# A change to a kernel

A Trainium2 kernel in raw Bass. Each change is traced through the code before it is run; then its result is given, and at the end why.

## The inputs

The reference program's inputs, by name, type and shape:

~~~text
L0_attn_x: float32 [2, 2048, 256]
L0_attn_Wq: float32 [256, 256]
L0_attn_bq: float32 [256]
L0_attn_Wk: float32 [256, 256]
L0_attn_bk: float32 [256]
L0_attn_Wv: float32 [256, 256]
L0_attn_bv: float32 [256]
L0_attn_Wo: float32 [256, 256]
L0_attn_bo: float32 [256]
L0_ffn_wqkv: float32 [2, 256, 1536]
L0_ffn_q_scale: float32 [2, 64]
L0_ffn_k_scale: float32 [2, 64]
L0_ffn_wo: float32 [2, 512, 256]
L0_ffn_ln_g: float32 [2, 256]
L0_ffn_ln_b: float32 [2, 256]
L0_ffn_w1: float32 [2, 256, 1364]
L0_ffn_b1: float32 [2, 1364]
L0_ffn_w2: float32 [2, 682, 256]
L0_ffn_b2: float32 [2, 256]
~~~

## The kernel

This version passes the check below. Parts that the changes do not touch are left out, as marked.

~~~python
from contextlib import ExitStack
import concourse.bass as bass
import numpy as np
from concourse import mybir
F32 = mybir.dt.float32
F32R = mybir.dt.float32r
ACT = mybir.ActivationFunctionType
ALU = mybir.AluOpType
AX = mybir.AxisListType
P = 128
B, T, C = 2, 2048, 256
NT = B * T // P
TB = T // P
H1, D1 = 16, 16
NH = B * H1
NC = C // P
# ... lines 17 to 24 left out
class Step:
    def __init__(self, t, tiles):
        self.t, self.tiles = t, tiles
    def exists(self, d):
        return 0 <= self.t + d < self.tiles
# ... lines 30 to 37 left out
    def slot(self, d, n=4):
# ... lines 39 to 50 left out
    return [Step(t, tiles) for t in range(first, last + 1)]
GROUP = 4
QKV_LEAD = 4
SPLIT_ROWS = 3 * D1
SCORE_ROWS = SPLIT_ROWS + 2
# ... lines 56 to 66 stand in the diff
        sem = nc.alloc_semaphore
        HD = D1 // 2
        w_sb = sb("wqkv1_sb", [P, NC, 3 * C])
        w_hi, w_lo = sb("wqkv1_hi", [P, NC, 3 * C], F32R), sb("wqkv1_lo", [P, NC, 3 * C], F32R)
        bias_sb = sb("bqkv1_sb", [P, 3 * C])
        bias_hi, bias_parts = sb("bqkv1_hi", [P, 3 * C], F32R), sb("bqkv1_parts", [P, 3 * C], F32R)
        two_ones = sb("two_ones", [P, P], F32R)
        cos_sb = sb("cos1_sb", [P, TB, HD])
# ... lines 75 to 81 left out
        xn = sb("xn0", [P, 4, C])
        xT_hi, xT_lo = sb("xT0_hi", [P, 2, C], F32R), sb("xT0_lo", [P, 2, C], F32R)
        qk = sb("qk0", [P, 2, 2 * C])
        qk_cos = sb("qk_cos", [P, 2, 2 * C])
        qk_sin = sb("qk_sin", [P, 2, 2 * C])
# ... lines 87 to 103 stand in the diff
        STORES = 8
        CHUNKS = (slice(0, 1), slice(1, 4), slice(4, TB), slice(TB, NT))
        FIRST_OF_CHUNK = {chunk.start: c for c, chunk in enumerate(CHUNKS)}
        x_tiles = ins["x"].rearrange("b (t p) c -> p b t c", p=P)
        steps = range(-QKV_LEAD, NT + 3)
        exists = lambda v: 0 <= v < NT
        block = ctx.enter_context(nc.Block())
        identity(nc, block, ident, ident_made)
        @block.sync
        def _(sp):
            for c, here in enumerate(CHUNKS):
                b = here.start // TB
# ... lines 116 to 134 stand in the diff
        def _(dve):
            nc.vector.memset(two_ones[:].bitcast(F32), 0.0).then_inc(ones_made, 1)
# ... lines 137 to 143 stand in the diff
                    dve.wait_ge(rstd_made, v + 1)
                    nc.vector.scalar_tensor_tensor(nmr[:, s:s + 1], mv[:, s, 0:1], -1.0, rstd[:, s:s + 1], ALU.mult, ALU.mult).then_inc(nmr_made, 1)
                if exists(t + 4):
                    v = t + 4
                    if v in FIRST_OF_CHUNK:
                        dve.wait_ge(x_loaded[FIRST_OF_CHUNK[v]], 16)
                    nc.vector.bn_stats(stats[:, v % 4, :], x_sb[:, v, :]).then_inc(stats_made, 1)
                if t == -1:
                    dve.wait_ge(w_rounded, 2)
                    nc.vector.tensor_tensor(w_lo[:], w_sb[:], w_hi[:], ALU.subtract)
                    nc.vector.tensor_tensor(bias_parts[SECOND:P], bias_sb[SECOND:P], bias_hi[SECOND:P], ALU.subtract).then_inc(w_split, 1)
# ... lines 155 to 186 stand in the diff
            pool.wait_ge(half_made, 1)
            for t in steps:
                if exists(t + 4):
                    v, s = t + 4, (t + 4) % 4
                    pool.wait_ge(mv_made, v + 1)
                    nc.gpsimd.tensor_scalar(var_eps[:, s:s + 1], mv[:, s, 1:2], EPS, None, ALU.add).then_inc(var_made, 1)
                    pool.wait_ge(var_made, v + 1)
                    nc.gpsimd.tensor_tensor(out=rstd[:, s:s + 1], in0=var_eps[:, s:s + 1], in1=minus_half[:], op=ALU.pow).then_inc(rstd_made, 1)
# ... lines 195 to 240 stand in the diff
            act.dma_start(bias_sb[:], ins["bqkv1"].partition_broadcast(P)).then_inc(bias_loaded, 16)
            act.dma_start(cos_sb[:], ins["cos1"].rearrange("(t p) d -> p t d", p=P)).then_inc(cos_loaded, 16)
            act.dma_start(sin_sb[:], ins["sin1"].rearrange("(t p) (s d) -> p t s d", p=P, s=2)).then_inc(sin_loaded, 16)
            for t in steps:
# ... lines 245 to 251 stand in the diff
                    nc.scalar.activation(xn[:, s], x_sb[:, t + 2, :], ACT.Identity, bias=nmr[:, s:s + 1], scale=rstd[:, s:s + 1]).then_inc(xn_made, 1)
                if t == -2:
                    act.wait_ge(weights_loaded, 16)
                    nc.scalar.copy(w_hi[:], w_sb[:]).then_inc(w_rounded, 1)
                    act.wait_ge(bias_loaded, 16)
                    nc.scalar.copy(bias_parts[0:SECOND], bias_sb[0:SECOND])
# ... lines 258 to 275 stand in the diff
PROBS = 3 * BLOCKS
VW = 32
HALF = 256
LEAD = 5
AHEAD = BLOCKS * (TB + LEAD) - 1
ROWS_STEP, OUT_STEP = TB - 3, 3
PIECES, PIECE = NH - 2, 576
def local_mask(nc, pool, mask_sb):
    mask_made = nc.alloc_semaphore("mask_made")
    nc.gpsimd.memset(mask_sb[:], 0.0).then_inc(mask_made, 1)
    pool.wait_ge(mask_made, 1)
    for keys in (slice(0, P), slice(2 * P, 3 * P)):
        nc.gpsimd.affine_select(out=mask_sb[:, keys], in_=mask_sb[:, keys], compare_op=ALU.is_ge, fill=NO_KEY,
# ... lines 289 to 304 stand in the diff
        o_raw = sb("o_raw", [P, 4, 4, D1 + 1])
        rsum, minus_ones = sb("rsum", [P, 4, 4]), sb("minus_ones", [P, 4, 4])
# ... lines 307 to 330 stand in the diff
            items = [("rows", 0)] + [("exp", 0, s, j) for s in range(LEAD) for j in range(BLOCKS)]
            for n, left in heads():
                for d, s in steps():
                    for j in range(BLOCKS):
                        if left >= d:
                            items.append(("exp", n + d, s, j))
                        if j == 2 and (d, s) == (0, ROWS_STEP) and left >= 1:
                            items.append(("rows", n + 1))
# ... lines 339 to 343 left out
        def _(sp):
            def load_rows(slot, n):
                sp.wait_ge(scores_freed, number["rows", n] + 1)
                for part in range(2):
                    row = q_stack[SPLIT_ROWS + part:SPLIT_ROWS + part + 1, slot, :].rearrange("a (t c) -> a t c", c=P)
                    sp.dma_start(row.bitcast(F32), m_rows[part * TB:(part + 1) * TB].bitcast(F32)).then_inc(rows_loaded[slot], 16)
            load_rows(0, 0)
# ... lines 351 to 359 stand in the diff
                if left > 1:
                    sp.wait_ge(raw_split, n + 1)
                    for part, tile in enumerate((raw_hi, raw_lo)):
                        sp.dma_start(pieces_dram[n, part], tile[:].bitcast(F32)).then_inc(raw_stored, 16)
                    sp.wait_ge(raw_stored, 32 * (n + 1))
        @block.gpsimd
        def _(pool):
            nc.gpsimd.memset(m_parts[:], 0.0).then_inc(consts_made, 1)
            nc.gpsimd.memset(v_ones[:], 0.0).then_inc(consts_made, 1)
            pool.wait_ge(consts_made, 2)
# ... lines 370 to 376 stand in the diff
                nc.gpsimd.tensor_copy(v_ones[:, slot, :, 0:D1], V1[:, n]).then_inc(v_made, 1)
            def write_output(n):
                pool.wait_ge(scores_freed, number["out", n] + 1)
                nc.gpsimd.tensor_tensor(out=rsum[:], in0=o_raw[:, :, :, D1], in1=minus_ones[:], op=ALU.pow).then_inc(rsum_made, 1)
                pool.wait_ge(rsum_made, n + 1)
                nc.gpsimd.tensor_tensor(out=QO[:, n // H1 * TB:(n // H1 + 1) * TB, n % H1].rearrange("p (j c) d -> p c j d", j=4), in0=o_raw[:, :, :, 0:D1],
                                        in1=rsum[:].unsqueeze(3).to_broadcast([P, 4, 4, D1]), op=ALU.mult).then_inc(o_made, 1)
            local_mask(nc, pool, mask_sb)
            split_max_and_v(0, 0)
            for n, left in heads():
                if left > 1:
# ... lines 388 to 390 left out
                    nc.gpsimd.tensor_tensor(out=raw_lo[:], in0=raw[:], in1=raw_hi[:], op=ALU.subtract).then_inc(raw_split, 1)
                if left > 0:
                    split_max_and_v((n + 1) % BODY, n + 1)
                write_output(n)
        @block.tensor
        def _(pe):
            def begin(item):
# ... lines 398 to 423 stand in the diff
            def weigh(r, s, half):
                if s == 0:
                    pe.wait_ge(v_made, r + 1)
                    if r:
                        pe.wait_ge(pv_copied, r)
                pe.wait_ge(scores_freed, number["exp", r, s, BLOCKS - 1] + 1)
                columns = slice(half * HALF, (half + 1) * HALF)
# ... lines 431 to 441 left out
            def output_item(r):
                pe.wait_ge(pv_copied, r + 1)
                out = begin(("out", r))
                for c in range(4):
                    last = nc.tensor.transpose(out[:, c * P:(c + 1) * P], o_stage[:, c * P:(c + 1) * P], ident[:])
                last.then_inc(scores_ready, 1)
            def step(r, d, s, left, first=False):
# ... lines 449 to 457 stand in the diff
                        weigh_earlier(r, d, s, 1, 0, left, first)
                    if j == 2 and (d, s) == (0, ROWS_STEP) and left >= 1:
# ... lines 460 to 471 stand in the diff
                for d, s in steps():
                    step(n, d, s, left)
        @block.scalar
        def _(act):
            def take(item):
                act.wait_ge(scores_ready, number[item] + 1)
                return scores[:, number[item] % BANKS1]
            def copy_rows(n):
                nc.scalar.copy(m_rows[:], take(("rows", n))[0:2 * TB, 0:P]).then_inc(scores_freed, 1)
            def copy_output(n):
# ... lines 482 to 484 left out
                nc.scalar.copy(o_raw[:], src.rearrange("p (c j d) -> p c j d", c=4, j=4)[:, :, :, 0:D1 + 1]).then_inc(scores_freed, 1)
            def exponentiate(r, s, j):
                src = take(("exp", r, s, j))
                at = BLOCKS * (TB * r + s) + j
                if j == 0 and at >= PROBS:
                    act.wait_ge(pv_done, TB * r + s - PROBS // BLOCKS + 1)
                nc.scalar.activation(probs[:, at % PROBS], src, ACT.Exp, scale=float(D1) ** -0.5).then_inc(scores_freed, 1)
# ... lines 492 to 495 left out
            for n, left in heads():
                for d, s in steps():
                    for j in range(BLOCKS):
                        if (d, s, j) == (1, 1, 1):
                            act.wait_ge(pv_done, TB * (n + 1))
                            nc.scalar.copy(o_stage[:], pv[:]).then_inc(pv_copied, 1)
                        if left >= d:
                            exponentiate(n + d, s, j)
                        if j == 2 and (d, s) == (0, ROWS_STEP) and left >= 1:
                            copy_rows(n + 1)
                        if j == 2 and (d, s) == (1, OUT_STEP):
# ... lines 507 to 522 stand in the diff
        sb = lambda n, s, d=F32: ctx.enter_context(nc.sbuf_tensor(n, s, d))
        ps = lambda n, s, d=F32: ctx.enter_context(nc.psum_tensor(n, s, d))
        sem = nc.alloc_semaphore
        w_sb = sb("wo1_sb", [P, NC, C])
# ... lines 527 to 536 left out
        psT = ps("psT2", [P, 4, 512])
# ... lines 538 to 542 left out
        STORES = (0, 6, 11, 14, TB)
# ... lines 544 to 546 left out
        def _(sp):
            sp.dma_start(w_sb[:], ins["wo1"].rearrange("(k p) n -> p k n", p=P)).then_inc(weights_loaded, 16)
            sp.dma_start(bias_sb[:], ins["bo1"].partition_broadcast(P)).then_inc(bias_loaded, 16)
            load_weights(sp)
            sp.wait_ge(x1_stored, 16 * (len(STORES) - 1))
# ... lines 552 to 586 left out
        def _(act):
            def normalise(dst, src, j, s):
                return nc.scalar.activation(dst, src, ACT.Identity, bias=nmr[:, j, s:s + 1], scale=rstd[:, j, s:s + 1])
            for st in OUT_STEPS:
# ... lines 591 to 596 left out
                if st.exists(-5):
                    act.wait_ge(nmr_made[1], st.t - 4)
                    normalise(x_sb[:, st.tile(-5), :], x1_sb[:, (st.t - 5) % 2, st.position(-5), :], 1, st.slot(-5))
                    done = st.t - 4
# ... lines 601 to 635 left out
INNER = H2 * D2
# ... lines 637 to 645 left out
BANKS = 8
PAIR = 2 * P
QKV = "kqv"
PLACES, LAYER_COLUMNS = {}, 0
# ... lines 650 to 669 left out
    return step.exists(d) and of_pair in (None, step.tile_of_pair(0))
# ... lines 671 to 691 left out
class Weights:
    def __init__(self, nc, ctx):
        sb = lambda n, s, d=F32: ctx.enter_context(nc.sbuf_tensor(n, s, d))
        sem = nc.alloc_semaphore
        both = lambda n, s: (sb(f"{n}_hi", s, F32R), sb(f"{n}_lo", s, F32R))
        self.wqkv = both("wqkv2", [P, 3, NC, INNER])
        self.wo = both("wo2", [P, INNER // P, C])
        self.w1 = both("w1", [P, NC, W1_CHUNKS * P])
        self.w2 = both("w2", [P, HC, C])
        self.qk_scale = sb("qk_scale_sb", [P, LAYERS, 2, D2])
        self.cos = sb("cos2_sb", [P, TB, 2, D2 // 2])
        self.sin = sb("sin2_sb", [P, TB, 2, D2 // 2])
        self.ln_g = sb("ln_g_sb", [P, LAYERS, NC])
        self.ln_b = sb("ln_b_sb", [P, LAYERS, NC])
        self.b1 = sb("b1_sb", [P, LAYERS, W1_CHUNKS])
        self.b1_dve = sb("b1_dve", [P, LAYERS, W1_CHUNKS])
        self.b2 = sb("b2_sb", [P, LAYERS, C])
        self.wqkv_loaded = [sem(f"wqkv2_arrived{a}") for a in range(3)]
        self.wo_loaded, self.w1_loaded, self.w2_loaded = (sem(f"{n}_arrived") for n in ("wo2", "w1", "w2"))
        self.loaded_act, self.loaded_dve, self.loaded_pool = (sem(f"loaded3_{x}") for x in ("act", "dve", "pool"))
    def load_split(self, sp, split_dram, tiles, loaded, name, l):
        at, n = PLACES[name]
        shape = tiles[0].shape[1:]
        for part, tile in enumerate(tiles):
# ... lines 716 to 728 left out
        for name, tile, loaded in (("qk_scale", self.qk_scale, self.loaded_dve), ("b2", self.b2, self.loaded_pool)):
            sp.dma_start(tile[:], ins[name].partition_broadcast(P)).then_inc(loaded, 16)
        for name, tile, loaded in (("ln_g", self.ln_g, self.loaded_act), ("ln_b", self.ln_b, self.loaded_act),
                                   ("b1", self.b1, self.loaded_act), ("b1", self.b1_dve, self.loaded_dve)):
# ... lines 733 to 738 left out
def feed_forward_phase(nc, weights, split_dram, x_sb, free_space, x1_dram, out, mask_sb, ident):
    with ExitStack() as ctx:
        sb = lambda n, s, d=F32: ctx.enter_context(nc.sbuf_tensor(n, s, d))
        sem = nc.alloc_semaphore
        (wqkv_hi, wqkv_lo), (wo_hi, wo_lo), (w1_hi, w1_lo), (w2_hi, w2_lo) = weights.wqkv, weights.wo, weights.w1, weights.w2
        qks_sb, cos_sb, sin_sb, b2_sb = weights.qk_scale, weights.cos, weights.sin, weights.b2
        lng_sb, lnb_sb, b1_sb, b1_dve = weights.ln_g, weights.ln_b, weights.b1, weights.b1_dve
        def buffers_in(space):
            used = [0]
            def take(*shape):
                n = int(np.prod(shape))
                view = space[:, used[0]:used[0] + n]
                used[0] += n
                assert used[0] <= space.shape[1]
                names = "abcd"[:len(shape)]
                return view.rearrange(f"p ({' '.join(names)}) -> p {' '.join(names)}", **dict(zip(names, shape)))
# ... lines 755 to 761 left out
        xT_hi, xT_lo = sb("xT3_hi", [P, 2, 2 * P], F32R), sb("xT3_lo", [P, 2, 2 * P], F32R)
        carry_hi, carry_lo = sb("carry_hi", [P, 4, 1], F32R), sb("carry_lo", [P, 4, 1], F32R)
        squares = in_free(2, INNER)
        qk = in_free(2, INNER)
        qk_cos = in_free(2, INNER)
        qk_sin = in_free(2, INNER)
        qk_rot = squares
# ... lines 769 to 800 left out
        ps = [ctx.enter_context(nc.psum_tensor(f"bank{b}", [P, 512], F32)) for b in range(BANKS)]
# ... lines 802 to 813 left out
        qk_copied, scales_made, cos_table_made, sin_table_made = (sem(n) for n in ("qk3_copied", "scales_made", "cos_table_made", "sin_table_made"))
# ... lines 815 to 819 left out
        xT_rounded, oT_rounded, hT_rounded = sem("xT_rounded"), sem("oT_rounded"), sem("hT_rounded")
# ... lines 821 to 865 left out
        def _(pool):
# ... lines 867 to 877 left out
            for st in STEPS:
# ... lines 879 to 902 left out
                if st.exists(hidden_stage(st)):
                    for j in range(3):
                        piece, rows = pieces_of(st)[j]
# ... lines 906 to 923 left out
        def _(pe):
# ... lines 925 to 936 left out
            def project(st, name, out):
                i = QKV.index(name)
                for k in range(NC):
                    for n, (x_part, w_part) in enumerate(((xT_hi, wqkv_hi), (xT_hi, wqkv_lo), (xT_lo, wqkv_hi))):
                        last = nc.tensor.matmul(out[:], x_part[:, st.slot(2, 2), k * P:(k + 1) * P], w_part[:, i, k],
                                                start=(k == 0 and n == 0), stop=(k == NC - 1 and n == 2))
                end(last, name)
# ... lines 944 to 952 left out
            for st in STEPS:
                t = st.t
                if st.exists(1):
# ... lines 956 to 959 left out
                    for both in ((0, 1), (2, 3)):
                        outs = [begin(f"S{j}", t + 1) for j in both]
                        for u in range(2):
                            for j, out in zip(both, outs):
                                h = PAIRS[j][u]
                                rows = slice(h % 2 * D2, (h % 2 + 1) * D2)
                                at = 2 * u * P + blocks[0] * P
# ... lines 967 to 1124 left out
        def _(dve):
# ... lines 1126 to 1135 left out
            def mask_and_maximum(st, j):
# ... lines 1137 to 1139 left out
                at = blocks[0] * P
# ... lines 1141 to 1162 left out
            for st in STEPS:
# ... lines 1164 to 1190 left out
                if st.exists(0):
                    half = hn[:, st.tile_of_pair(0)]
# ... lines 1193 to 1233 left out
                if st.exists(2):
                    dve.wait_ge(rot_made, t + 3)
                    dve.wait_ge(sin_rnorm_made, 4 * (t + 2) + 3)
                    nc.vector.tensor_tensor(qk_rot[:, 1].rearrange("p (h d) -> p h d", d=D2), qk_cos[:, 1].rearrange("p (h d) -> p h d", d=D2),
                                            rnorm[:, st.slot(2, 2), 1].unsqueeze(2).to_broadcast([P, H2, D2]), ALU.mult).then_inc(rotary_done, 1)
                if st.exists(1):
                    dve.wait_ge(oT_rounded, t + 2)
                    nc.vector.tensor_tensor(oT_lo[:].rearrange("p c t -> p (c t)"), bank("oT")[:], oT_hi[:].rearrange("p c t -> p (c t)"), ALU.subtract).then_inc(by_dve, 1)
                    if st.t == NT - 3:
                        dve.drain().then_inc(wqkv_free[2], 1)
                if st.exists(hidden_stage(st)):
                    layer = st.layer(hidden_stage(st))
                    for j, (piece, rows) in enumerate(pieces_of(st)):
                        dve.wait_ge(gate_made, 3 * (t - 1) + j + 1)
                        column = piece if piece < HW else 2 * HW
                        nc.vector.scalar_tensor_tensor(act_full[rows, j], bank(f"H{piece}")[rows, 0:PAIR], b1_dve[rows, layer, column:column + 1],
                                                       gate[rows, j], ALU.add, ALU.mult).then_inc(hidden_made, 1)
                    if st.t == NT:
                        dve.drain().then_inc(w1_free, 1)
                if st.exists(1):
                    src = item("Y", t + 1)
                    nc.vector.tensor_tensor(x_mid[:, st.slot(1)], src[:, 0:C], x_sb[:, st.tile(1), :], ALU.add).then_inc(x_mid_made, 1)
                    if st.t == NT - 2:
                        dve.drain().then_inc(wo_free, 1)
def program(nc, ins, out):
    with ExitStack() as ctx:
        hold = lambda c, n, s, d=F32: c.enter_context(nc.sbuf_tensor(n, s, d))
        x_sb = hold(ctx, "x_sb", [P, NT, C])
        ident = hold(ctx, "ident", [P, P])
        mask_sb = hold(ctx, "mask_sb", [P, 3 * P])
        x1_dram = nc.dram_tensor("x1_dram", (P, NT, C), F32).ap()
        qk_dram = nc.dram_tensor("qk_dram", (2, 2, NH, D1, T), F32).ap()
        split_dram = nc.dram_tensor("split_dram", (2, P, PIECES * PIECE), F32).ap()
        with ExitStack() as till_fed:
# ... lines 1268 to 1277 stand in the diff
            feed_forward_phase(nc, weights, split_dram, x_sb, free_space, x1_dram, out, mask_sb, ident)
def kernel(**inputs):
    import numpy as np
    import concourse.bacc as bacc
# ... lines 1282 to 1287 left out
    half = np.arange(0, D2, 2, dtype=f32)
# ... lines 1289 to 1327 left out
    ins = {k: nc.dram_tensor("in_" + k, v.shape, mybir.dt.from_np(v.dtype), kind="ExternalInput").ap()
# ... lines 1329 to 1333 left out
~~~

## The check

Each version is built for the chip and then run in the instruction-level simulator with its race detector on. The run must end, and the outputs must be finite and agree with the reference within bounds. A version can fail by a data race, a semaphore race, a deadlock, NaN or inf, wrong values, a read of memory that it has not written, or a refusal by the build. The simulator fills memory that was never written with NaN and refuses most reads of bytes that still belong to an earlier tile.

## Change 1, to the kernel above

~~~diff
--- before.py
+++ after.py
@@ -56,11 +56,49 @@
 SECOND = P // 2
 BODY = 3
 LOADS = 6
-def load_head(sp, qk_dram, stacks, n, row0, loaded):
-    for what, (stack, parts) in enumerate(zip(stacks, ((0, 1, 0), (0, 0, 1)))):
-        for i, part in enumerate(parts):
-            sp.dma_start(stack[row0 + i * D1:row0 + (i + 1) * D1, n % BODY, :].bitcast(F32), qk_dram[what, part, n]).then_inc(loaded[n % BODY], 16)
-def project_phase(nc, ins, x_sb, QO, V1, qk_dram, stacks, for_max_loaded, for_scores_loaded, ident):
+class Maxima:
+    def __init__(self, nc, ctx):
+        sb = lambda n, s, d=F32: ctx.enter_context(nc.sbuf_tensor(n, s, d))
+        sem = nc.alloc_semaphore
+        self.q_stack, self.k_stack = (sb(name, [P, BODY, T], F32R) for name in ("q_stack", "k_stack"))
+        self.mx = sb("mx", [P, BODY, TB, 2])
+        self.head_max = sb("head_max", [P, BODY, TB])
+        self.aux = ctx.enter_context(nc.psum_tensor("aux", [P, UNITS, 2, 512], F32))
+        self.for_max_loaded, self.for_scores_loaded = ([sem(f"{name}_loaded{slot}") for slot in range(BODY)] for name in ("for_max", "for_scores"))
+        self.max_in_psum, self.max_taken, self.maxima_taken = sem("max_in_psum"), sem("max_taken"), sem("maxima_taken")
+    def load_head(self, sp, qk_dram, n, row0, loaded):
+        for what, (stack, parts) in enumerate(((self.q_stack, (0, 1, 0)), (self.k_stack, (0, 0, 1)))):
+            for i, part in enumerate(parts):
+                sp.dma_start(stack[row0 + i * D1:row0 + (i + 1) * D1, n % BODY, :].bitcast(F32), qk_dram[what, part, n]).then_inc(loaded[n % BODY], 16)
+    def score(self, nc, pe, m, begun=None):
+        r, (tile, block_of_keys) = m // (BLOCKS * TB), divmod(m % (BLOCKS * TB), BLOCKS)
+        unit, half = divmod(m, 2)
+        if (tile, block_of_keys) == (0, 0):
+            pe.wait_ge(self.for_max_loaded[r % BODY], 16 * LOADS * (r // BODY + 1))
+        if half == 0 and unit >= UNITS:
+            pe.wait_ge(self.max_taken, unit - UNITS + 1)
+        rows = slice(SECOND, SECOND + SPLIT_ROWS)
+        last = nc.tensor.matmul(self.aux[:, unit % UNITS, half], self.q_stack[rows, r % BODY, tile * P:(tile + 1) * P],
+                                self.k_stack[rows, r % BODY, block_of_keys * 512:(block_of_keys + 1) * 512], start=True, stop=True)
+        if half == 1:
+            last.then_inc(self.max_in_psum, 1)
+        elif begun is not None:
+            last.then_inc(begun, 1)
+    def take(self, nc, dve, unit):
+        n, tile, half = unit // (2 * TB), unit // 2 % TB, unit % 2
+        dve.wait_ge(self.max_in_psum, unit + 1)
+        nc.vector.reduce_max(self.mx[:, n % BODY, tile, half:half + 1], self.aux[:, unit % UNITS].rearrange("p a k -> p (a k)"), AX.X).then_inc(self.max_taken, 1)
+        if n and unit % (2 * TB) == 0:
+            self.take_head(nc, dve, n - 1)
+    def take_head(self, nc, dve, n):
+        dve.wait_ge(self.max_taken, 2 * TB * (n + 1))
+        nc.vector.tensor_tensor(self.head_max[:, n % BODY], self.mx[:, n % BODY, :, 0], self.mx[:, n % BODY, :, 1], ALU.max).then_inc(self.maxima_taken, 1)
+FIRST_MAXIMA, MAXIMA_PER_STEP = 22, 3
+def maxima_at(t):
+    done = MAXIMA_PER_STEP * (t - FIRST_MAXIMA)
+    return range(done, done + MAXIMA_PER_STEP) if FIRST_MAXIMA <= t < NT + 3 else range(0)
+EARLY_MAXIMA = MAXIMA_PER_STEP * (NT + 3 - FIRST_MAXIMA)
+def project_phase(nc, ins, x_sb, QO, V1, qk_dram, maxima, ident):
     with ExitStack() as ctx:
         sb = lambda n, s, d=F32: ctx.enter_context(nc.sbuf_tensor(n, s, d))
         ps = lambda n, s, d=F32: ctx.enter_context(nc.psum_tensor(n, s, d))
@@ -87,17 +125,14 @@
         qk_rot = sb("qk_rot0", [P, 2, 2 * C])
         of_QO = QO[:].rearrange("p n h d -> p (n h d)")
         hiT, loT = (of_QO[:, part].rearrange("p (g c t) -> p g c t", g=2, c=4) for part in (slice(0, 8 * GROUP * P), slice(8 * GROUP * P, 16 * GROUP * P)))
-        psT = ps("psT0", [P, 2, 512])
-        psQK = ps("psQK0", [P, 2, 512])
-        psV = ps("psV0", [P, 2, 512])
-        psR = ps("psR0", [P, 2, 512])
+        psT, psQK, psV, psR = (ps(name, [P, 512]) for name in ("psT0", "psQK0", "psV0", "psR0"))
         x_loaded = [sem(f"x_loaded{c}") for c in range(4)]
         weights_loaded, bias_loaded, cos_loaded, sin_loaded = sem("w1_loaded"), sem("bias1_loaded"), sem("cos1_loaded"), sem("sin1_loaded")
         ident_made, half_made, ones_made, minus_ones_made = sem("ident_made"), sem("half0_made"), sem("ones1_made"), sem("minus_ones_made")
         w_rounded, w_split = sem("w1_rounded"), sem("w1_split")
         stats_made, mv_made, var_made, rstd_made, nmr_made = (sem(f"{n}0_made") for n in ("stats", "mv", "var", "rstd", "nmr"))
         xn_made, xT_in_psum, xT_rounded, xT_split = sem("xn0_made"), sem("xT0_in_psum"), sem("xT0_rounded"), sem("xT0_split")
-        proj_done, qk_copied, v_copied = sem("proj0_done"), sem("qk0_copied"), sem("v0_copied")
+        qk_done, v_done, qk_copied, v_copied = sem("qk0_done"), sem("v0_done"), sem("qk0_copied"), sem("v0_copied")
         cos_done, sin_done, rot_done = sem("cos0_done"), sem("sin0_done"), sem("rot0_done")
         qkT_in_psum, qkT_rounded, qkT_split = sem("qkT_in_psum"), sem("qkT_rounded"), sem("qkT_split")
         stored = [sem(f"qkT_stored{g}") for g in range(2)]
@@ -116,19 +151,21 @@
                 sp.dma_start(x_sb[:, here], x_tiles[:, b, here.start - b * TB:here.stop - b * TB]).then_inc(x_loaded[c], 16)
             for g in range(NT // GROUP):
                 b, tokens = g * GROUP // TB, slice(g * GROUP % TB * P, (g * GROUP % TB + GROUP) * P)
+                if g == TB // GROUP:
+                    for half in range(2):
+                        sp.wait_ge(stored[half], 16 * STORES * (g // 2))
+                    maxima.load_head(sp, qk_dram, 0, SECOND, maxima.for_max_loaded)
+                if g == TB // GROUP + 1:
+                    maxima.load_head(sp, qk_dram, 1, SECOND, maxima.for_max_loaded)
+                if g == TB // GROUP + 2:
+                    sp.wait_ge(minus_ones_made, 1)
+                    maxima.load_head(sp, qk_dram, 0, 0, maxima.for_scores_loaded)
                 sp.wait_ge(qkT_split, GROUP * (g + 1))
                 for part, tile in enumerate((hiT, loT)):
                     for c in range(4):
                         heads = slice(b * H1 + c % 2 * (H1 // 2), b * H1 + (c % 2 + 1) * (H1 // 2))
                         rows = qk_dram[c // 2, part, heads].rearrange("h d t -> (h d) t")
                         sp.dma_start(rows[:, tokens], tile[:, g % 2, c]).then_inc(stored[g % 2], 16)
-                if g == TB // GROUP:
-                    for half in range(2):
-                        sp.wait_ge(stored[half], 16 * STORES * (g // 2 + (half == 0)))
-                    load_head(sp, qk_dram, stacks, 0, SECOND, for_max_loaded)
-                    load_head(sp, qk_dram, stacks, 1, SECOND, for_max_loaded)
-                    sp.wait_ge(minus_ones_made, 1)
-                    load_head(sp, qk_dram, stacks, 0, 0, for_scores_loaded)
             for g in range(2):
                 sp.wait_ge(stored[g], 16 * STORES * (NT // GROUP // 2))
         @block.vector
@@ -137,7 +174,7 @@
             dve.wait_ge(ones_made, 1)
             for row in (0, SECOND):
                 nc.vector.memset(two_ones[row:row + 1].bitcast(F32), 1.0).then_inc(ones_made, 1)
-            nc.vector.memset(stacks[1][SECOND // 2:SECOND].bitcast(F32), -1.0).then_inc(minus_ones_made, 1)
+            nc.vector.memset(maxima.k_stack[SECOND // 2:SECOND].bitcast(F32), -1.0).then_inc(minus_ones_made, 1)
             for t in steps:
                 if exists(t + 3):
                     v, s = t + 3, (t + 3) % 4
@@ -155,32 +192,40 @@
                 if exists(t + 1):
                     s = (t + 1) % 2
                     dve.wait_ge(xT_rounded, t + 2)
-                    nc.vector.tensor_tensor(xT_lo[:, s], psT[:, s, 0:C], xT_hi[:, s], ALU.subtract).then_inc(xT_split, 1)
+                    nc.vector.tensor_tensor(xT_lo[:, s], psT[:, 0:C], xT_hi[:, s], ALU.subtract).then_inc(xT_split, 1)
+                for unit in maxima_at(t - 1)[2:]:
+                    maxima.take(nc, dve, unit)
                 if exists(t + 4):
                     dve.wait_ge(stats_made, t + 5)
                     nc.vector.bn_aggr(mv[:, (t + 4) % 4, :], stats[:, (t + 4) % 4, :]).then_inc(mv_made, 1)
-                if exists(t):
+                if exists(t) and t < FIRST_MAXIMA:
                     s = t % 2
                     if t == 0:
                         dve.wait_ge(cos_loaded, 16)
                     dve.wait_ge(qk_copied, t + 1)
                     if t >= 2:
                         dve.wait_ge(rot_done, t - 1)
-                    nc.vector.tensor_tensor(qk_cos[:, s].rearrange("p (h d) -> p h d", d=HD), psQK[:, s].rearrange("p (h d) -> p h d", d=HD),
+                    nc.vector.tensor_tensor(qk_cos[:, s].rearrange("p (h d) -> p h d", d=HD), qk[:, s].rearrange("p (h d) -> p h d", d=HD),
                                             cos_sb[:, t % TB, :].unsqueeze(1).to_broadcast([P, 4 * H1, HD]), ALU.mult).then_inc(cos_done, 1)
-                if exists(t - 1):
+                for unit in maxima_at(t)[0:1]:
+                    maxima.take(nc, dve, unit)
+                if exists(t - 1) and t - 1 < FIRST_MAXIMA:
                     s = (t - 1) % 2
                     dve.wait_ge(sin_done, t)
                     dve.wait_ge(cos_done, t)
                     nc.vector.tensor_tensor(qk_rot[:, s], qk_cos[:, s], qk_sin[:, s], ALU.add).then_inc(rot_done, 1)
+                for unit in maxima_at(t)[1:2]:
+                    maxima.take(nc, dve, unit)
                 if exists(t - 2):
                     v = t - 2
                     g, at = v // GROUP, v % GROUP
                     dve.wait_ge(qkT_rounded, v + 1)
                     if g >= 2 and at == 0:
                         dve.wait_ge(stored[g % 2], 16 * STORES * (g // 2))
-                    nc.vector.tensor_tensor(loT[:, g % 2, :, at * P:(at + 1) * P].bitcast(F32R), psR[:, v % 2].rearrange("p (c t) -> p c t", c=4),
+                    nc.vector.tensor_tensor(loT[:, g % 2, :, at * P:(at + 1) * P].bitcast(F32R), psR[:].rearrange("p (c t) -> p c t", c=4),
                                             hiT[:, g % 2, :, at * P:(at + 1) * P], ALU.subtract).then_inc(qkT_split, 1)
+            for unit in maxima_at(NT + 2)[2:]:
+                maxima.take(nc, dve, unit)
         @block.gpsimd
         def _(pool):
             nc.gpsimd.memset(minus_half[:], -0.5).then_inc(half_made, 1)
@@ -195,46 +240,69 @@
                 if exists(t):
                     if t == 0:
                         pool.wait_ge(sin_loaded, 16)
-                    pool.wait_ge(cos_done, t + 1)
+                    s = t % 2
+                    if t >= FIRST_MAXIMA:
+                        pool.wait_ge(qk_copied, t + 1)
+                        pool.wait_ge(rot_done, t - 1)
+                        nc.gpsimd.tensor_tensor(out=qk_cos[:, s].rearrange("p (h d) -> p h d", d=HD), in0=qk[:, s].rearrange("p (h d) -> p h d", d=HD),
+                                                in1=cos_sb[:, t % TB, :].unsqueeze(1).to_broadcast([P, 4 * H1, HD]), op=ALU.mult).then_inc(cos_done, 1)
+                    else:
+                        pool.wait_ge(cos_done, t + 1)
                     v = qk[:, t % 2].rearrange("p (h s d) -> p h s d", s=2, d=HD)
                     o = qk_sin[:, t % 2].rearrange("p (h s d) -> p h s d", s=2, d=HD)
                     for half in range(2):
                         sn = sin_sb[:, t % TB, half, :].unsqueeze(1).to_broadcast([P, 2 * H1, HD])
                         last = nc.gpsimd.tensor_tensor(out=o[:, :, half], in0=v[:, :, 1 - half], in1=sn, op=ALU.mult)
                     last.then_inc(sin_done, 1)
+                    if t >= FIRST_MAXIMA:
+                        pool.wait_ge(sin_done, t + 1)
+                        pool.wait_ge(cos_done, t + 1)
+                        pool.wait_ge(qkT_in_psum, t - 1)
+                        nc.gpsimd.tensor_tensor(out=qk_rot[:, s], in0=qk_cos[:, s], in1=qk_sin[:, s], op=ALU.add).then_inc(rot_done, 1)
         @block.tensor
         def _(pe):
             pe.wait_ge(ident_made, 2)
             pe.wait_ge(ones_made, 3)
+            def find_maxima(units):
+                for unit in units:
+                    for m in (2 * unit, 2 * unit + 1):
+                        maxima.score(nc, pe, m)
+            def project(s, out, columns):
+                nc.tensor.matmul(out, two_ones[:], bias_parts[:, columns], start=True, stop=False)
+                for k in range(NC):
+                    for n, (x_part, w_part) in enumerate(((xT_hi, w_hi), (xT_hi, w_lo), (xT_lo, w_hi))):
+                        last = nc.tensor.matmul(out, x_part[:, s, k * P:(k + 1) * P], w_part[:, k, columns], start=False, stop=(k == NC - 1 and n == 2))
+                return last
             for t in steps:
                 if exists(t + 1):
                     pe.wait_ge(xn_made, t + 2)
+                    if t + 1 >= 1:
+                        pe.wait_ge(xT_split, t + 1)
                     for k in range(NC):
-                        last = nc.tensor.transpose(psT[:, (t + 1) % 2, k * P:(k + 1) * P], xn[:, (t + 1) % 4, k * P:(k + 1) * P], ident[:])
+                        last = nc.tensor.transpose(psT[:, k * P:(k + 1) * P], xn[:, (t + 1) % 4, k * P:(k + 1) * P], ident[:])
                     last.then_inc(xT_in_psum, 1)
                 if exists(t):
-                    s = t % 2
                     if t == 0:
                         pe.wait_ge(w_split, 1)
                     pe.wait_ge(xT_split, t + 1)
-                    if t >= 2:
-                        pe.wait_ge(cos_done, t - 1)
-                        pe.wait_ge(v_copied, t - 1)
-                    for out, columns, done in ((psQK[:, s], slice(0, 2 * C), None), (psV[:, s, 0:C], slice(2 * C, 3 * C), proj_done)):
-                        nc.tensor.matmul(out, two_ones[:], bias_parts[:, columns], start=True, stop=False)
-                        for k in range(NC):
-                            for n, (x_part, w_part) in enumerate(((xT_hi, w_hi), (xT_hi, w_lo), (xT_lo, w_hi))):
-                                last = nc.tensor.matmul(out, x_part[:, s, k * P:(k + 1) * P], w_part[:, k, columns],
-                                                        start=False, stop=(k == NC - 1 and n == 2))
-                    last.then_inc(proj_done, 1)
+                    if t >= 1:
+                        pe.wait_ge(qk_copied, t)
+                    project(t % 2, psQK[:], slice(0, 2 * C)).then_inc(qk_done, 1)
+                find_maxima(maxima_at(t)[0:1])
+                if exists(t):
+                    if t >= 1:
+                        pe.wait_ge(v_copied, t)
+                    project(t % 2, psV[:, 0:C], slice(2 * C, 3 * C)).then_inc(v_done, 1)
+                find_maxima(maxima_at(t)[1:2])
                 if exists(t - 2):
                     v = t - 2
                     pe.wait_ge(rot_done, v + 1)
-                    if v >= 2:
-                        pe.wait_ge(qkT_split, v - 1)
+                    if v >= 1:
+                        pe.wait_ge(qkT_split, v)
                     for c in range(4):
-                        last = nc.tensor.transpose(psR[:, v % 2, c * P:(c + 1) * P], qk_rot[:, v % 2, c * P:(c + 1) * P], ident[:])
+                        last = nc.tensor.transpose(psR[:, c * P:(c + 1) * P], qk_rot[:, v % 2, c * P:(c + 1) * P], ident[:])
                     last.then_inc(qkT_in_psum, 1)
+                find_maxima(maxima_at(t)[2:])
         @block.scalar
         def _(act):
             act.dma_start(w_sb[:], ins["wqkv1"].rearrange("(k p) n -> p k n", p=P)).then_inc(weights_loaded, 16)
@@ -245,7 +313,7 @@
                 if exists(t + 1):
                     s = (t + 1) % 2
                     act.wait_ge(xT_in_psum, t + 2)
-                    nc.scalar.copy(xT_hi[:, s], psT[:, s, 0:C]).then_inc(xT_rounded, 1)
+                    nc.scalar.copy(xT_hi[:, s], psT[:, 0:C]).then_inc(xT_rounded, 1)
                 if exists(t + 2):
                     s = (t + 2) % 4
                     act.wait_ge(nmr_made, t + 3)
@@ -258,18 +326,20 @@
                     nc.scalar.copy(bias_hi[SECOND:P], bias_sb[SECOND:P]).then_inc(w_rounded, 1)
                 if exists(t):
                     b, s = t // TB, t % 2
-                    act.wait_ge(proj_done, t + 1)
+                    act.wait_ge(qk_done, t + 1)
                     if t >= 2:
                         act.wait_ge(sin_done, t - 1)
-                    nc.scalar.copy(qk[:, s], psQK[:, s]).then_inc(qk_copied, 1)
-                    nc.scalar.copy(V1[:, b * H1:(b + 1) * H1, t % TB, :], psV[:, s, 0:C].rearrange("p (h d) -> p h d", h=H1)).then_inc(v_copied, 1)
+                        act.wait_ge(cos_done, t - 1)
+                    nc.scalar.copy(qk[:, s], psQK[:]).then_inc(qk_copied, 1)
+                    act.wait_ge(v_done, t + 1)
+                    nc.scalar.copy(V1[:, b * H1:(b + 1) * H1, t % TB, :], psV[:, 0:C].rearrange("p (h d) -> p h d", h=H1)).then_inc(v_copied, 1)
                 if exists(t - 2):
                     v = t - 2
                     g, at = v // GROUP, v % GROUP
                     act.wait_ge(qkT_in_psum, v + 1)
                     if g >= 2 and at == 0:
                         act.wait_ge(stored[g % 2], 16 * STORES * (g // 2))
-                    nc.scalar.copy(hiT[:, g % 2, :, at * P:(at + 1) * P].bitcast(F32R), psR[:, v % 2].rearrange("p (c t) -> p c t", c=4)).then_inc(qkT_rounded, 1)
+                    nc.scalar.copy(hiT[:, g % 2, :, at * P:(at + 1) * P].bitcast(F32R), psR[:].rearrange("p (c t) -> p c t", c=4)).then_inc(qkT_rounded, 1)
 BLOCKS = T // 512
 BANKS1 = 3
 UNITS = 2
@@ -289,16 +359,14 @@
                                 base=0, pattern=[[1, P]], channel_multiplier=-1)
     nc.gpsimd.affine_select(out=mask_sb[:, P:2 * P], in_=mask_sb[:, P:2 * P], compare_op=ALU.is_ge, fill=NO_KEY,
                             base=0, pattern=[[-1, P]], channel_multiplier=1)
-def attention_phase(nc, raw_dram, split_dram, qk_dram, stacks, for_max_loaded, for_scores_loaded, QO, V1, mask_sb, ident):
+def attention_phase(nc, raw_dram, split_dram, qk_dram, maxima, QO, V1, mask_sb, ident):
     with ExitStack() as ctx:
         sb = lambda n, s, d=F32: ctx.enter_context(nc.sbuf_tensor(n, s, d))
         ps = lambda n, s, d=F32: ctx.enter_context(nc.psum_tensor(n, s, d))
         sem = nc.alloc_semaphore
-        q_stack, k_stack = stacks
+        q_stack, k_stack, head_max = maxima.q_stack, maxima.k_stack, maxima.head_max
         v_ones = sb("v_ones", [P, BODY, TB, VW])
         probs = sb("probs", [P, PROBS, 512])
-        mx = sb("mx", [P, BODY, TB, 2])
-        head_max = sb("head_max", [P, BODY, TB])
         m_parts = sb("m_parts", [P, P])
         m_rows = sb("m_rows", [2 * TB, P], F32R)
         o_stage = sb("o_stage", [P, 512])
@@ -307,24 +375,18 @@
         raw = sb("w_raw", [P, PIECE])
         raw_hi, raw_lo = sb("w_raw_hi", [P, PIECE], F32R), sb("w_raw_lo", [P, PIECE], F32R)
         scores = ps("scores", [P, BANKS1, 512])
-        aux = ps("aux", [P, UNITS, 2, 512])
         pv = ps("pv", [P, 512])
         consts_made, pool_step = sem("consts_made"), sem("pool_step")
         rows_loaded = [sem(f"rows_loaded{slot}") for slot in range(BODY)]
         head_begun = sem("head_begun")
         scores_ready, scores_freed = sem("scores_ready"), sem("scores_freed")
         pv_done, pv_copied, v_made = sem("pv_done"), sem("pv_copied"), sem("v_made")
-        max_in_psum, max_taken, maxima_taken = sem("max_in_psum"), sem("max_taken"), sem("maxima_taken")
         m_parts_made, rsum_made, o_made = sem("m_parts_made"), sem("rsum_made"), sem("o_made")
         raw_loaded, raw_rounded, raw_split, raw_stored = (sem(f"w_raw_{x}") for x in ("loaded", "rounded", "split", "stored"))
         pieces_dram = split_dram.rearrange("a p (n c) -> n a p c", c=PIECE)
         block = ctx.enter_context(nc.Block())
         def steps():
             return [(0, s) for s in range(LEAD, TB)] + [(1, s) for s in range(LEAD)]
-        def max_item(d, s, j):
-            a, local = divmod(BLOCKS * s + j + AHEAD, BLOCKS * TB)
-            return d + a, local // BLOCKS, local % BLOCKS
-        FIRST_ROWS = TB * 2 + 4
         def heads():
             return [(n, min(NH - 1 - n, 2)) for n in range(NH)]
         def bank_items():
@@ -351,9 +413,9 @@
             for n, left in heads():
                 if left > 0:
                     sp.wait_ge(head_begun, n + 1)
-                    load_head(sp, qk_dram, stacks, n + 1, 0, for_scores_loaded)
+                    maxima.load_head(sp, qk_dram, n + 1, 0, maxima.for_scores_loaded)
                 if left > 1:
-                    load_head(sp, qk_dram, stacks, n + 2, SECOND, for_max_loaded)
+                    maxima.load_head(sp, qk_dram, n + 2, SECOND, maxima.for_max_loaded)
                     sp.dma_start(raw[:], raw_dram[n]).then_inc(raw_loaded, 16)
                 if left > 0:
                     load_rows((n + 1) % BODY, n + 1)
@@ -370,7 +432,7 @@
             nc.gpsimd.memset(v_ones[:, :, :, D1:D1 + 1], 1.0)
             nc.gpsimd.memset(minus_ones[:], -1.0)
             def split_max_and_v(slot, n):
-                pool.wait_ge(maxima_taken, n + 1)
+                pool.wait_ge(maxima.maxima_taken, n + 1)
                 nc.gpsimd.tensor_copy(m_parts[:, 0:TB].bitcast(F32R), head_max[:, slot]).then_inc(pool_step, 1)
                 pool.wait_ge(pool_step, n + 1)
                 nc.gpsimd.tensor_tensor(out=m_parts[:, TB:2 * TB], in0=head_max[:, slot], in1=m_parts[:, 0:TB], op=ALU.subtract).then_inc(m_parts_made, 1)
@@ -398,26 +460,13 @@
                 if number[item] >= BANKS1:
                     pe.wait_ge(scores_freed, number[item] - BANKS1 + 1)
                 return scores[:, number[item] % BANKS1]
-            def score_for_max(r, tile, block_of_keys, begun=None):
-                if (tile, block_of_keys) == (0, 0):
-                    pe.wait_ge(for_max_loaded[r % BODY], 16 * LOADS * (r // BODY + 1))
-                unit, half = divmod(BLOCKS * (TB * r + tile) + block_of_keys, 2)
-                if half == 0 and unit >= UNITS:
-                    pe.wait_ge(max_taken, unit - UNITS + 1)
-                rows = slice(SECOND, SECOND + SPLIT_ROWS)
-                last = nc.tensor.matmul(aux[:, unit % UNITS, half], q_stack[rows, r % BODY, tile * P:(tile + 1) * P],
-                                        k_stack[rows, r % BODY, block_of_keys * 512:(block_of_keys + 1) * 512], start=True, stop=True)
-                if half == 1:
-                    last.then_inc(max_in_psum, 1)
-                elif begun is not None:
-                    last.then_inc(begun, 1)
             def maximum_rows(r):
                 pe.wait_ge(m_parts_made, r + 1)
                 nc.tensor.transpose(begin(("rows", r))[:, 0:P], m_parts[:], ident[:]).then_inc(scores_ready, 1)
             def score(r, s, j):
                 out = begin(("exp", r, s, j))
                 if (s, j) == (0, 0):
-                    pe.wait_ge(for_scores_loaded[r % BODY], 16 * LOADS * (r // BODY + 1))
+                    pe.wait_ge(maxima.for_scores_loaded[r % BODY], 16 * LOADS * (r // BODY + 1))
                     pe.wait_ge(rows_loaded[r % BODY], 32 * (r // BODY + 1))
                 nc.tensor.matmul(out, k_stack[0:SCORE_ROWS, r % BODY, s * P:(s + 1) * P],
                                  q_stack[0:SCORE_ROWS, r % BODY, j * 512:(j + 1) * 512], start=True, stop=True).then_inc(scores_ready, 1)
@@ -449,9 +498,9 @@
                 for j in range(BLOCKS):
                     if left >= d:
                         score(r + d, s, j)
-                    a, tile, block_of_keys = max_item(d, s, j)
-                    if left >= a:
-                        score_for_max(r + a, tile, block_of_keys, head_begun if (d, s, j) == (0, LEAD, 1) else None)
+                    ahead = BLOCKS * (TB * (r + d) + s) + j + AHEAD
+                    if ahead < BLOCKS * TB * NH:
+                        maxima.score(nc, pe, ahead, head_begun if (d, s, j) == (0, LEAD, 1) else None)
                     if j == 0:
                         weigh_earlier(r, d, s, 2, 1, left, first)
                     if j == (3 if s == 1 else 2):
@@ -460,12 +509,9 @@
                         maximum_rows(r + 1)
                     if j == 2 and (d, s) == (1, OUT_STEP) and not first:
                         output_item(r)
-            for m in range(AHEAD):
-                score_for_max(m // (BLOCKS * TB), m // BLOCKS % TB, m % BLOCKS)
-                if m % 2:
-                    nc.tensor.matmul(scores[:, BANKS1 - 1, 0:2 * P], V1[:, 0, 0:TB // 2].rearrange("p t d -> p (t d)"), V1[:, 0].rearrange("p t d -> p (t d)"), start=True, stop=True)
-                if m == 2 * FIRST_ROWS - 1:
-                    maximum_rows(0)
+            for m in range(2 * EARLY_MAXIMA, AHEAD):
+                maxima.score(nc, pe, m)
+            maximum_rows(0)
             for s in range(LEAD):
                 step(-1, 1, s, 2, first=True)
             for n, left in heads():
@@ -507,16 +553,9 @@
                             copy_output(n)
         @block.vector
         def _(dve):
-            def head_maximum(n):
-                dve.wait_ge(max_taken, 2 * TB * (n + 1))
-                nc.vector.tensor_tensor(head_max[:, n % BODY], mx[:, n % BODY, :, 0], mx[:, n % BODY, :, 1], ALU.max).then_inc(maxima_taken, 1)
-            for unit in range(2 * TB * NH):
-                n, tile, half = unit // (2 * TB), unit // 2 % TB, unit % 2
-                dve.wait_ge(max_in_psum, unit + 1)
-                nc.vector.reduce_max(mx[:, n % BODY, tile, half:half + 1], aux[:, unit % UNITS].rearrange("p a k -> p (a k)"), AX.X).then_inc(max_taken, 1)
-                if n and unit % (2 * TB) == 0:
-                    head_maximum(n - 1)
-            head_maximum(NH - 1)
+            for unit in range(EARLY_MAXIMA, 2 * TB * NH):
+                maxima.take(nc, dve, unit)
+            maxima.take_head(nc, dve, NH - 1)
 OUT_STEPS = steps_of(-2, NT + 4, NT)
 def output_phase(nc, ins, x_sb, QO, ident, x1_dram, load_weights):
     with ExitStack() as ctx:
@@ -1268,10 +1307,9 @@
             QO = hold(till_fed, "QO", [P, NT, H1, D1])
             with ExitStack() as heads:
                 V1 = hold(heads, "V1", [P, NH, TB, D1])
-                stacks = [heads.enter_context(nc.sbuf_tensor(name, [P, BODY, T], F32R)) for name in ("q_stack", "k_stack")]
-                for_max_loaded, for_scores_loaded = ([nc.alloc_semaphore(f"{name}_loaded{slot}") for slot in range(BODY)] for name in ("for_max", "for_scores"))
-                project_phase(nc, ins, x_sb, QO, V1, qk_dram, stacks, for_max_loaded, for_scores_loaded, ident)
-                attention_phase(nc, ins["ff_weights"], split_dram, qk_dram, stacks, for_max_loaded, for_scores_loaded, QO, V1, mask_sb, ident)
+                maxima = Maxima(nc, heads)
+                project_phase(nc, ins, x_sb, QO, V1, qk_dram, maxima, ident)
+                attention_phase(nc, ins["ff_weights"], split_dram, qk_dram, maxima, QO, V1, mask_sb, ident)
             weights = Weights(nc, till_fed)
             output_phase(nc, ins, x_sb, QO, ident, x1_dram, lambda sp: weights.load(sp, ins, split_dram))
             free_space = QO[:].rearrange("p n t d -> p (n t d)")
~~~

### Trace

1. Hunks in order.
 - `Maxima`: takes over `q_stack`, `k_stack`, `mx`, `head_max`, `aux`, the for-max and for-scores semaphores, and the scoring and reduce code.
 - PSUM: `psT`, `psQK`, `psV`, `psR` go from two banks to one each. `proj_done` becomes `qk_done` and `v_done`.
 - SP: head loads move before the stores of groups 4, 5 and 6.
 - DVE: `maxima.take` calls are interleaved. `qk_cos` now reads `qk`, not PSUM. DVE does cos and rot only for tiles below 22.
 - Pool: does cos and rot for tiles 22 to 31.
 - PE: waits for the single banks, plus `find_maxima`.
 - ACT: extra `cos_done` wait and split copies.
 - Attention: starts at m = 2 * `EARLY_MAXIMA`, unit `EARLY_MAXIMA`.
 - `program`: builds `Maxima` under `heads`.

2. PSUM count. Project phase: four one-bank tensors plus `aux` at 2 × 2 banks is 8. Attention: `scores` 3, `pv` 1, `aux` 4 is 8. The Trainium skill gives 8 banks of 2 KiB per partition, so both fit exactly. In SBUF, `mx` adds 3·16·2·4 = 384 bytes and `head_max` 192 to the project phase; that growth is small. `UNITS` and `BLOCKS` are defined later in the module but looked up only at call time.

3. Are single banks protected?
 - `psT`: the transpose of tile t+1 waits `xT_split` t+1, so tile t was subtracted. That DVE subtract itself waited `xT_rounded`, so the ACT read is finished too.
 - `psQK`: `pe.wait_ge(qk_copied, t)`; ACT is now its only reader.
 - `psV`: `v_copied` t.
 - `psR`: `qkT_split` v, behind `qkT_rounded`.
 ACT and DVE do not read one bank at once, since each subtract waits for the copy.

4. `qk` slot reuse: ACT at t waits `sin_done` t-1 and `cos_done` t-1, so both readers of tile t-2 are done. At t = 2 that is 1 and 1. This covers the moved read of `qk` by DVE.

5. Head loads. At g = 4, SP waits `stored[0]` and `stored[1]` at 16·8·2 = 256. Only groups 0, 2 and 1, 3 have been issued on them, so all of batch 0 is in DRAM before heads 0 and 1 are read. The stack writes hit rows 64 to 111, while the -1 memset is on rows 32 to 63. The rows 0 to 47 load waits `minus_ones_made`. All bytes have a writer before PE waits 96 on `for_max_loaded`.

6. Counts of maxima. `steps` ends at t = 34; 22 to 34 is 13 steps, 39 units, m from 0 to 77. `AHEAD` is 4·21 - 1 = 83. Attention scores m 78 to 82, and the first `ahead` is 83. `head_begun` falls at (0, LEAD, 1): an offset of 1 + 83 = 84 is even, so half 0 increments it. DVE resumes at unit 39. Head 0's `take_head` runs after unit 32, inside the project phase, so `maximum_rows(0)` has its input.

7. Deadlock between PE and DVE? At t = 22 PE does units 0, 1, 2. Unit 2 waits `max_taken` 1, which DVE gives after its step-22 `bn_aggr`. At t = 23, unit 3 needs 2 (DVE step 22), unit 4 needs 3, which DVE takes at step 23 via `maxima_at(t - 1)[2:]` after `xT_lo`. PE's transpose for that `xT_lo` comes first in its step. DVE's `loT` of step 22 needs transposes that PE issues before unit 2. At t = 34 the trailing loop takes unit 38. No cycle appears.

8. Pool's new operands are SBUF only, so the ban on GpSimd in PSUM is kept. Pool waits `cos_done` and `sin_done` before its add, and `rot_done` t-1 before reusing a `qk_cos` or `qk_sin` slot.

9. Now the handover of two counters from DVE to Pool. `cos_done`: tile 21 is incremented by DVE, tile 22 by Pool. Pool at t = 21 executed `pool.wait_ge(cos_done, t + 1)`, that is 22, so DVE's increment precedes Pool's. That counter is ordered.

10. `rot_done`: DVE increments for tiles 0 to 21, tile 21 in its step 22 (`exists(t - 1) and t - 1 < FIRST_MAXIMA`). Pool increments for tile 22 in its step 22. Is DVE's tile 21 ordered before Pool's tile 22? Pool's waits at t = 22: `mv_made` 27; `var_made` 27, Pool's own increment; `qk_copied` 23; `rot_done` 21, which covers tiles 0 to 20 only; `sin_done` 23 and `cos_done` 23, both now Pool's own last increments; `qkT_in_psum` 21.

11. Follow those back.
 - `mv_made` 27: `bn_aggr` of DVE step 22, which stands before the unit-0 take and the tile-21 rot.
 - `qk_copied` 23: ACT copy behind `qk_done` 23, `sin_done` 21, `cos_done` 21. PE's project of tile 22 needs `xT_split` 23, from DVE step 21.
 - `qkT_in_psum` 21: PE transposes tile 20 after `rot_done` 21 and `qkT_split` 20, which DVE makes in step 21. PE's units 0 and 1 before that have no `max_taken` wait, since unit < `UNITS`.
 None of these requires DVE's tile-21 add. DVE has the unit-0 reduce in front of it, so delay is allowed.

12. Consequence: with DVE late, `rot_done` goes 21 to 22 by Pool's tile 22. PE at t = 23, v = 21, passes `pe.wait_ge(rot_done, v + 1)`, that is 22, and reads `qk_rot` slot 1, which DVE may not have written for tile 21. Likewise Pool at t = 23 waits `rot_done` 22 and overwrites `qk_cos` slot 1, which DVE's tile-21 add may still read. One count, two unordered incrementers: a wait that different increments can meet. In likely timing DVE finishes first, because Pool's cos, sin and add are three long steps, so values may be right, but nothing enforces it.

13. Later trips: from tile 23 on Pool alone increments. `max_taken` and `maxima_taken` are DVE's only, `max_in_psum` PE's only. No second handover has this gap.

14. Weighing: banks, loads, counts and progress close. The fault left is `rot_done` at the tile 21 to 22 handover. The data hazards on `qk_rot` and `qk_cos` slot 1 are its results, so the ambiguous semaphore is expected to be reported first, with a plain data race as second candidate. Forecast: failure by a semaphore race.

Verdict before the run: it fails with a semaphore race (chance of passing: 10 in 100).

### Result

The version passed the check.

## Why change 1 passed

A near version failed with a data race:

~~~text
RaceCondition: Single-core race (core 0)
WRITE(qk_rot0) without proper synchronization with prior op READ(qk_rot0) which is PE instruction #455, but this WRITE is only synchronized with PE instructions through #443.
Prior Instruction I-1571 :  PE Matmult wait:S[qkT_split]>=20 out=[dt.float32@psR0_set:[[512, 128], [1, 128]]] in=[dt.float32@ident_set:[[128, 128], [1, 128]], dt.float32@qk_rot0_set:[[1024, 128], [1, 128]]] start_tensor_calc=True stop_tensor_calc=True is_transpose=True tile_size=(128, 128) tile_position=(0, 0) 
[cut]
~~~

From that version to this one:

~~~diff
--- before.py
+++ after.py
@@ -258,4 +258,5 @@
                         pool.wait_ge(sin_done, t + 1)
                         pool.wait_ge(cos_done, t + 1)
+                        pool.wait_ge(qkT_in_psum, t - 1)
                         nc.gpsimd.tensor_tensor(out=qk_rot[:, s], in0=qk_cos[:, s], in1=qk_sin[:, s], op=ALU.add).then_inc(rot_done, 1)
         @block.tensor
~~~

The riskiest change moves the `qk_rot` add for tiles 22 to 31 from DVE to Pool. On DVE the buffer was protected indirectly: before writing tile t's slot, that queue had passed `dve.wait_ge(qkT_rounded, v + 1)` for tile t-2, so PE had finished transposing it. Pool has no such predecessor. `pool.wait_ge(qkT_in_psum, t - 1)` replaces it: at t = 22 it waits for 21, the transposes of tile 20, the last occupant of slot 0.

The near version lacks only that line. Its message names a write of `qk_rot0` against a PE transpose that waited `qkT_split` for 20, which is tile 20, with synchronization only through an earlier PE instruction.

The `rot_done` handover also holds. Pool's tile-22 increment may precede DVE's tile-21 one, but both later users have another wait. PE at t = 23 scores units 3 and 4 before transposing tile 21, waiting `max_taken` 2 and 3; DVE makes those after its tile-21 add. Pool at t = 23 first waits `mv_made` 28, from DVE step 23. The Trainium skill calls the VectorE queue strict FIFO. The deciding rule comes from the code: a reused slot that a compute instruction overwrites needs a wait or an explicit drain covering its last reader. Which of the two increments came first in the run is not shown.

On a chip. No chip run of this version is shown, and a pass in the simulator leaves that open.

The trace in hindsight. Step 12 went wrong. It said PE at t = 23 passes `pe.wait_ge(rot_done, v + 1)` and may read tile 21 too early, but looked at that wait alone. Just before it in PE's queue stands `find_maxima(maxima_at(t)[1:2])`, unit 4, whose `pe.wait_ge(self.max_taken, unit - UNITS + 1)` needs 3. Step 7 had already written that number down.

The same step's claim about Pool overwriting `qk_cos` slot 1 is false too: `pool.wait_ge(mv_made, v + 1)` at t = 23 needs 28, and DVE issues that `bn_aggr` after the tile-21 add. The suspected second hazard is therefore absent from the passing version. Step 12's closing words that nothing enforces the order, and step 14, which calls `rot_done` the fault left and rests its forecast on it, are false for the same reasons. Steps 10 and 11 are right that the two increments are unordered, but that alone corrupts nothing here, and the checker did not refuse it.

Step 8 covered reuse of `qk_cos` and `qk_sin` but not of `qk_rot`, so the added `qkT_in_psum` wait was never credited.

To carry over. When an operation moves to another engine, check which earlier waits on the old queue protected its output slot. Where a counter changes incrementer, check each waiter's other preceding waits before calling the ambiguity a fault.
